# A change to a kernel

A Trainium2 kernel in raw Bass. Each change is traced through the code before it is run; then its result is given, and at the end why.

## The inputs

From the reference program:

~~~python
kernel_name = 'mk_prb_d1_jaxref_r8_ec47f4'
_drawn_inputs = setup_inputs
def setup_inputs(seed: int=0):
    np.random.seed(seed)
    _w = jnp.asarray
    def _L0_attn_setup():
        import jax, jax.numpy as jnp
        import numpy as np
        import math
        N_HEADS = 16
        def _rope_cache(seq_len, head_dim, dtype):
            half = head_dim // 2
            inv_freq = 1.0 / 10000.0 ** (jnp.arange(half, dtype=jnp.float32) / half)
            t = jnp.arange(seq_len, dtype=jnp.float32)
            freqs = jnp.einsum('t,f->tf', t, inv_freq)
            cos = jnp.repeat(jnp.cos(freqs), 2, axis=-1).astype(dtype)
            sin = jnp.repeat(jnp.sin(freqs), 2, axis=-1).astype(dtype)
            return (cos, sin)
        def _rotate_half(x):
            x1 = x[..., ::2]
            x2 = x[..., 1::2]
            return jnp.stack((-x2, x1), axis=-1).reshape(x.shape)
        key = jax.random.key(seed)
        ks = jax.random.split(key, 5)
        B, T, D = (2, 256, 256)
        s = 1.0 / math.sqrt(D)
        return {'x': jax.random.normal(ks[0], (B, T, D), dtype=jnp.float32), 'Wq': jax.random.normal(ks[1], (D, D), dtype=jnp.float32) * s, 'Wk': jax.random.normal(ks[2], (D, D), dtype=jnp.float32) * s, 'Wv': jax.random.normal(ks[3], (D, D), dtype=jnp.float32) * s, 'Wo': jax.random.normal(ks[4], (D, D), dtype=jnp.float32) * s}
    _L0_attn_in = _L0_attn_setup()
    def _L0_ffn_setup():
        import jax, jax.numpy as jnp
        import numpy as np
        BF16 = jnp.bfloat16
        E4M3 = jnp.float8_e4m3fn
        FEATURES = 256
        HIDDEN = 1024
        B, S = (4, 256)
        def _qdot(x, w, out_dtype=BF16):
            return jnp.dot(x.astype(E4M3), w.astype(E4M3), preferred_element_type=out_dtype)
        key = jax.random.key(seed)
        k1, k2, k3 = jax.random.split(key, 3)
        x = jax.random.normal(k1, (B, S, FEATURES), dtype=BF16)
        w_gating = jax.random.normal(k2, (2, FEATURES, HIDDEN), dtype=jnp.float32) / np.sqrt(FEATURES)
        w_linear = jax.random.normal(k3, (HIDDEN, FEATURES), dtype=jnp.float32) / np.sqrt(HIDDEN)
        return {'x': x, 'w_gating': w_gating, 'w_linear': w_linear}
    _L0_ffn_in = _L0_ffn_setup()
    _d = {'L0_attn_x': _L0_attn_in['x'], 'L0_attn_Wq': _L0_attn_in['Wq'], 'L0_attn_Wk': _L0_attn_in['Wk'], 'L0_attn_Wv': _L0_attn_in['Wv'], 'L0_attn_Wo': _L0_attn_in['Wo'], 'L0_ffn_w_gating': _L0_ffn_in['w_gating'], 'L0_ffn_w_linear': _L0_ffn_in['w_linear']}
    _x0 = _d['L0_attn_x']
    _d['L0_attn_x'] = jax.random.normal(jax.random.fold_in(jax.random.key(seed), 1), (4, 512, 256), dtype=_x0.dtype)
    del _x0
    return _d
def setup_inputs(seed=0):
    import zlib
    import numpy as np
    out = dict(_drawn_inputs(seed))
    spreads = {}
    factors = {}
    for name, (base, spread) in spreads.items():
        noise = np.random.default_rng([zlib.crc32(name.encode()), seed]).standard_normal(out[name].shape)
        drawn = base * np.exp(spread * noise) if base else spread * noise
        out[name] = jnp.asarray(drawn.astype(out[name].dtype))
    for name, factor in factors.items():
        out[name] = (out[name] * factor).astype(out[name].dtype)
    return out
~~~

## The kernel

This version passes the check below. Parts that the changes do not touch are left out, as marked.

~~~python
from contextlib import ExitStack
import numpy as np
import concourse.bass as bass
from concourse import mybir
ALU = mybir.AluOpType
ACT = mybir.ActivationFunctionType
AX = mybir.AxisListType
F32, F32R, BF16 = mybir.dt.float32, mybir.dt.float32r, mybir.dt.bfloat16
FP8, U16, U32 = mybir.dt.float8e4, mybir.dt.uint16, mybir.dt.uint32
P = 128
B, T, D = 4, 512, 256
H, HD = 16, 16
F = 1024
TT = T // P
C = D // P
FM = F // P
HG = 4
G = H // HG
MROW = 4 * HD
SCALE = HD ** -0.5
EPS = 1e-5
NEG = -1e30
ROUND = 1.5 * 2.0 ** 20
TINY = 2.0 ** -6
ROUND_B = 1.5 * 2.0 ** 4
HALF = 64
ROWS = 3 * HD
MROWS = ROWS + 2
PAIRS = [(3, 0, 1), (3, 1, 1), (2, 0, 1), (2, 1, 1), (1, 0, 2), (0, 0, 2)]
NP = len(PAIRS)
NX = 2 * NP
STEPS = B * G
TILE_EXPS = ((3, 4), (2, 8), (1, 10), (0, 12))
EARLY = 2 * (TT - 1)
LAST_UNITS = ((1,), (2,), (3,), (4, 5))
PARTS = ((0, 0), (0, 1), (1, 0))
def width(tile):
    return P * (tile + 1)
def build(nc, x, wq, wk, wv, wo, w_gating, w_linear, rope, out):
    with ExitStack() as ctx:
        def sb(name, shape, dt=F32, at=ctx):
            return at.enter_context(nc.sbuf_tensor(name, shape, dt))
        def sem(name):
            return ctx.enter_context(nc.semaphore(name))
        q_scr = nc.dram_tensor("q_scr", [B, C, 8, 3, HD, T], F32, kind="Internal").ap()
        k_scr = nc.dram_tensor("k_scr", [B, C, 8, 3, HD, T], F32, kind="Internal").ap()
        res = sb("res", [P, B * TT, D])
        v_all = sb("v_all", [P, B * C, TT, P])
        w_qkv = [sb(f"w_qkv_{part}", [P, C, 3 * D], F32R) for part in "hl"]
        w_o = [sb(f"w_o_{part}", [P, C, D], F32R) for part in "hl"]
        w_gu8 = sb("w_gu8", [P, 2, C, F], BF16)
        w_dn8 = sb("w_dn8", [P, FM, D], BF16)
        ident = sb("ident", [P, P])
        mask_b = sb("mask_b", [P, P], BF16)
        pick_b = sb("pick_b", [P, 3 * HALF], BF16)
        rope_sb = sb("rope_sb", [P, TT, 32])
        q_st, k_st = [sb("q_st0", [P, 2, T], F32R)], [sb("k_st0", [P, 2, T], F32R)]
        with ExitStack() as prep:
            w_gu = [sb(f"w_raw_gu{n}", [P, C, F], at=prep) for n in range(2)]
            w_dn = sb("w_raw_dn", [P, FM, D], at=prep)
            w_raw = sb("w_raw", [P, 4 * C, D], at=prep)
            w_mag = sb("w_mag", [P, 2, F], at=prep)
            w_big = sb("w_big", [P, 2, F], at=prep)
        q_st += [sb(f"q_st{g}", [P, 2, T], F32R) for g in range(1, G)]
        k_st += [sb(f"k_st{g}", [P, 2, T], F32R) for g in range(1, G)]
        sb("spare", [P, 6 * 1024])
        stats = sb("stats", [P, TT, 6])
        mean_var = sb("mean_var", [P, TT, 2])
        rstd = sb("rstd", [P, TT])
        half = sb("half", [P, TT])
        offset = sb("offset", [P, TT])
        shift = sb("shift", [P, 1])
        warm = sb("warm", [P, 1])
        v_st = [sb(f"v_st{n}", [P, TT, HG, 32]) for n in range(2)]
        m_t = sb("m_t", [2 * HG * TT, P], F32R)
        m_neg = [sb(f"m_neg{n}", [P, HG, TT]) for n in range(2)]
        m_parts = [sb(f"m_parts{n}", [P, 2, HG, TT], F32R) for n in range(2)]
        denom = [sb(f"denom{n}", [P, TT, HG]) for n in range(2)]
        with ExitStack() as pa:
            act8 = sb("act8", [P, FM, T], BF16, at=pa)
            xn = sb("xn", [P, TT, D], at=pa)
            hl = sb("hl", [P, 2, 4, T], F32R, at=pa)
            xn_t = [sb(f"xn_t_{part}", [P, C, T], F32R, at=pa) for part in "hl"]
            xn_8 = sb("xn_8", [P, C, T], FP8, at=pa)
            xn_t8 = sb("xn_t8", [P, C, T], BF16, at=pa)
            rot1 = [sb(f"rot1_{n}", [P, 2 * D], at=pa) for n in range(2)]
            rot2 = [sb(f"rot2_{n}", [P, 2 * D], at=pa) for n in range(2)]
            qk = [sb(f"qk{n}", [P, 2 * D], at=pa) for n in range(2)]
            gate = [sb(f"gate{n}", [P, 2, T], BF16, at=pa) for n in range(2)]
            up = [sb(f"up{n}", [P, 2, T], BF16, at=pa) for n in range(2)]
            prod = sb("prod", [P, 2, T], BF16, at=pa)
            big = [sb(f"big{n}", [P, 2, T], BF16, at=pa) for n in range(2)]
            summed = [sb(f"summed{n}", [P, 2, T], BF16, at=pa) for n in range(2)]
        with ExitStack() as pb:
            attn = sb("attn", [P, C, TT, P], at=pb)
            attn_t = [sb(f"attn_t_{part}", [P, C, TT, P], F32R, at=pb) for part in "hl"]
            pv_sb = sb("pv_sb", [P, T], at=pb)
            probs = [{t: sb(f"probs{n}_{t}", [P, HG, width(t)], at=pb) for t in range(TT)}
                     for n in range(2)]
        def ps(name, shape):
            return ctx.enter_context(nc.psum_tensor(name, shape, F32))
# ... lines 102 to 108 left out
        PV_BANK = 6
        DOWN_BANK = (0, 1, 3, 2)
        LAST_DOWN_BANK = (4, 5, 6, 7)
        W_BANK = (0, 1, 2, 3)
# ... lines 113 to 121 left out
        s_xn, s_xt, s_xh, s_xl = sem("xn_ready"), sem("xn_turned"), sem("xn_t_hi_ready"), sem("xn_t_lo_ready")
        s_off = sem("ln_offset_ready")
        s_x8, s_xb = sem("xn_8_ready"), sem("xn_t8_ready")
        s_qkv, s_rot, s_ve = sem("qkv_done"), sem("rotary_products"), sem("v_copied")
        s_qk, s_qkt, s_hi, s_lo = sem("qk_ready"), sem("qk_turned"), sem("hi_ready"), sem("lo_ready")
        s_ga, s_up, s_gel, s_upc = sem("gate_done"), sem("up_done"), sem("gelu_done"), sem("up_copied")
        s_prod, s_pst = sem("product_done"), sem("rounding_step")
        s_a8, s_a8v = sem("act8_ready"), sem("act8_last_ready")
        s_down, s_res = sem("down_done"), sem("res_done")
        s_scr = sem("parts_stored")
        s_stk = [sem(f"stack_loaded{g}") for g in range(G)]
        s_ml = [sem(f"max_loaded{g}") for g in range(G)]
        s_e1, s_e1r = sem("early_s1_done"), sem("early_s1_reduced")
        s_pair, s_free = sem("pair_filled"), [sem("pair_x_free"), sem("pair_y_free")]
        s_mh, s_m = sem("max_hi_ready"), sem("max_parts_ready")
        s_mt, s_mte = sem("max_turned"), sem("max_turned_copied")
        s_s2, s_exp, s_sel = sem("s2_done"), sem("exp_done"), sem("probs_masked")
        s_vz, s_vs = sem("v_stack_set"), sem("v_stack_ready")
        s_pv, s_pve = sem("pv_done"), sem("pv_copied")
# ... lines 141 to 144 left out
        def w_chunk(n):
            return w_gu[n // 2][:, n % 2, :] if n < 4 else w_dn[:, 4 * (n - 4):4 * (n - 3), :].rearrange(
                "p m d -> p (m d)")
        def w8_chunk(n):
            return w_gu8[:, n // 2, n % 2, :] if n < 4 else w_dn8[:, 4 * (n - 4):4 * (n - 3), :].rearrange(
                "p m d -> p (m d)")
        out_t = out.rearrange("b (t p) d -> b p t d", p=P)
        block = ctx.enter_context(nc.Block())
        def offloaded(j, k):
            return j == B - 1 and k > 1
        pair_order = [("s1", 0, u) for u in range(EARLY // 2, NP)] + [("s1", 1, 0)]
        for k in range(TT):
            if k == 1:
                pair_order.append(("max", 0, 0))
            pair_order += [("s1", 1, u) for u in LAST_UNITS[k]]
        for n in range(-1, STEPS):
            for u in range(NP):
                if n + 3 < STEPS:
                    pair_order.append(("s1", n + 3, u))
                if u == 0 and n > 0 and n % G == 0:
                    pair_order.append(("turn", n // G - 1, 1))
                if u in (1, 2) and n > 0 and n % G == 0:
                    pair_order.append(("y", n // G - 1, u - 1))
                if u == 2 and n + 2 < STEPS:
                    pair_order.append(("max", n + 2, 0))
                if u == 3 and n >= 0 and n % G == G - 1:
                    pair_order.append(("turn", n // G, 0))
        pair_order += [("y", B - 1, 0), ("turn", B - 1, 1)]
        place = {key: at for at, key in enumerate(pair_order)}
        def buffer(*key):
            return place[key] % 2
        def earlier(*key):
            return place[key] // 2
        def filled(*key):
            return place[key] + 1
        @block.sync
        def _(sp):
            for s, credit in ((s_qkt, 2), (s_down, TT), (s_prod, 2), (s_a8, 1), (s_a8v, 1), (s_pst, 1),
                              (s_qk, 2), (s_lo, 1), (s_res, 3), (s_scr, 192)):
                sp.sem_inc(s, credit)
            xr = x.rearrange("b (t p) d -> p (b t) d", p=P)
            sp.dma_start(res[:, 0:TT, :], xr[:, 0:TT, :]).then_inc(s_x0, 16)
            def load_w(n, w):
                sp.dma_start(w_raw[:, C * n:C * n + C, :],
                             w.rearrange("(c p) i -> p c i", p=P)).then_inc(s_w[n], 16)
            sp.dma_start(w_gu[0][:, 0, :], w_gating[0, 0:P]).then_inc(s_gu[0], 16)
            for n, w in enumerate((wq, wk, wv)):
                load_w(n, w)
            sp.dma_start(w_gu[0][:, 1, :], w_gating[0, P:2 * P]).then_inc(s_gu[1], 16)
            sp.dma_start(w_gu[1][:], w_gating[1].rearrange("(c p) f -> p c f", p=P)).then_inc(s_gu[2], 16)
            sp.dma_start(rope_sb[:], rope).then_inc(s_rope, 16)
            load_w(3, wo)
            sp.dma_start(w_dn[:], w_linear.rearrange("(m p) d -> p m d", p=P)).then_inc(s_dn, 16)
            for b in range(1, B):
                sp.dma_start(res[:, b * TT:(b + 1) * TT, :], xr[:, b * TT:(b + 1) * TT, :]).then_inc(s_x, 16)
                sp.wait_ge(s_x, 16 * b)
            sp.wait_ge(s_low, 2)
            for n in range(6):
                sp.wait_ge(s_w8[n], 1)
            sp.wait_ge(s_wt, 4)
            for g in range(1, G):
                for o in (0, HALF):
                    sp.dma_start(k_st[g][o + ROWS:o + MROWS].bitcast(F32),
                                 k_st[0][o + ROWS:o + MROWS].bitcast(F32)).then_inc(s_fill, 16)
            sp.wait_ge(s_fill, 32 * (G - 1))
            def store_parts(i):
                sp.wait_ge(s_hi, TT * i + TT)
                sp.wait_ge(s_lo, TT * i + TT + 1)
                for c in range(C):
                    for slot, part in ((0, 0), (1, 1), (2, 0)):
                        sp.dma_start(q_scr[i, c, :, slot], hl[:, part, c, :].bitcast(F32)).then_inc(s_scr, 16)
                    for slot, part in ((0, 0), (1, 0), (2, 1)):
                        sp.dma_start(k_scr[i, c, :, slot], hl[:, part, C + c, :].bitcast(F32)).then_inc(s_scr, 16)
                sp.wait_ge(s_scr, 192 * i + 384)
            def load_stacks(i, g):
                c, h0 = g // 2, HG * (g % 2)
                for o in range(2):
                    heads = slice(h0 + 2 * o, h0 + 2 * o + 2)
                    part = slice(HALF * o, HALF * o + ROWS)
                    sp.dma_start(q_st[g][part].bitcast(F32),
                                 q_scr[i, c, heads].rearrange("h a d t -> (a d) h t")).then_inc(s_stk[g], 16)
                    sp.dma_start(k_st[g][part].bitcast(F32),
                                 k_scr[i, c, heads].rearrange("h a d t -> (a d) h t")).then_inc(s_stk[g], 16)
            def store_max(n):
                g = n % G
                sp.wait_ge(s_free[buffer("max", n, 0)], earlier("max", n, 0) + 1)
                for a in range(2):
                    for o in range(2):
                        r = HALF * o + ROWS + a
                        row = q_st[g][r:r + 1].bitcast(F32).rearrange("r h (t q) -> r (h t) q", t=TT)
                        m = 16 * a + 8 * o
                        sp.dma_start(row, m_t[m:m + 8, :].bitcast(F32)).then_inc(s_ml[g], 16)
            def store_y(i):
                if i == B - 1:
                    sp.wait_ge(s_ye, 2)
                else:
                    for k in range(2):
                        sp.wait_ge(s_free[buffer("y", i, k)], earlier("y", i, k) + 1)
                sp.dma_start(out_t[bass.ds(i, 1)].rearrange("b p t d -> (b p) t d"),
                             res[:, bass.ds(TT * i, TT), :]).then_inc(s_out, 16)
            for i in range(B - 2):
                store_parts(i)
            for g in range(G):
                load_stacks(0, g)
            store_parts(B - 2)
            store_parts(B - 1)
            store_max(0)
            store_max(1)
            for n in range(STEPS):
                i, g = n // G, n % G
                if i + 1 < B:
                    sp.wait_ge(s_s2, NX * (n + 1))
                    load_stacks(i + 1, g)
                if n + 2 < STEPS:
                    store_max(n + 2)
                if i > 0 and g == 0:
                    store_y(i - 1)
            store_y(B - 1)
            sp.wait_ge(s_out, 16 * B)
        @block.gpsimd
        def _(pool):
# ... lines 266 to 273 left out
            pool.wait_ge(s_cpool, 4)
            for n, o in enumerate((0, HALF)):
                pool.affine_select(mask_b[o:o + HALF], mask_b[o:o + HALF], [[-1, P]], ALU.is_ge, NEG,
                                   base=0, channel_multiplier=1).then_inc(s_const, 1)
                pool.wait_ge(s_const, 2 * n + 1)
                pool.affine_select(pick_b[o:o + HALF], pick_b[o:o + HALF], [[-1, 3 * HALF]], ALU.not_equal, 1.0,
                                   base=HALF, channel_multiplier=1).then_inc(s_const, 1)
                pool.wait_ge(s_const, 2 * n + 2)
            def rstds(j):
# ... lines 283 to 292 left out
            pool.wait_ge(s_rstd, 1)
            for n, o in enumerate((0, HALF)):
                pool.memset(k_st[0][o + 32:o + HALF].bitcast(F32), 1.0).then_inc(s_low, 1)
                pool.wait_ge(s_low, n + 1)
            for n in range(2):
# ... lines 298 to 302 left out
            def w_round(n):
                pool.wait_ge(s_wsum, n + 1)
                pool.tensor_tensor(w8_chunk(n), w_chunk(n), w_big[:, n % 2, :], ALU.subtract).then_inc(s_w8[n], 1)
            def add_qk(j, k):
                pool.wait_ge(s_rot, TT * j + k + 1)
                pool.wait_ge(s_qkt, TT * j + k + 1)
                pool.tensor_tensor(qk[k % 2][:], rot1[k % 2][:], rot2[k % 2][:], ALU.add).then_inc(s_qk, 1)
            def body(i, last=False):
                for k in range(TT):
                    if k + 1 < TT:
                        add_qk(i, k + 1)
                        if k == 0 and not last:
                            rstds(i + 1)
                    if offloaded(i, k):
                        pool.wait_ge(s_pst, 3 * (TT * i + k) + 3)
                        pool.tensor_tensor(summed[k % 2][:], prod[:], big[k % 2][:], ALU.add).then_inc(s_pst, 1)
                    if k + 1 < TT or offloaded(i, k):
                        pool.wait_ge(s_pst, 3 * (TT * i + k) + 4)
                        pool.wait_ge(s_down, TT * i + TT)
                        pool.tensor_tensor(act8[:, 2 * k:2 * k + 2, :], summed[k % 2][:], big[k % 2][:],
                                           ALU.subtract).then_inc(s_a8 if k + 1 < TT else s_a8v, 1)
                if not last:
                    add_qk(i + 1, 0)
# ... lines 326 to 333 left out
            def load_v(i, g):
                src = v_all[:, bass.ds(C * i + g // 2, 1), :, 64 * (g % 2):64 * (g % 2) + 64]
                pool.tensor_copy(v_st[g % 2][:, :, :, 0:HD],
                                 src.rearrange("p o t (h d) -> p (o t) h d", h=HG)).then_inc(s_vs, 1)
            def select(n):
                for tile, exps in TILE_EXPS:
                    pool.wait_ge(s_exp, NX * n + exps)
                    diag = probs[n % 2][tile][:, :, 0:P]
                    pool.affine_select(diag, diag, [[0, HG], [1, P]], ALU.is_ge, 0.0,
                                       base=0, channel_multiplier=-1).then_inc(s_sel, 1)
# ... lines 344 to 352 left out
        def _(act):
# ... lines 354 to 362 left out
            def turned_w(n):
                act.wait_ge(s_wt, n + 1)
                dst = w_qkv[0][:, :, n * D:(n + 1) * D] if n < 3 else w_o[0][:]
                act.copy(dst, bank[W_BANK[n]].rearrange("p (c o) -> p c o", c=C)).then_inc(s_wh, 1)
            def turned_xn(j):
                act.wait_ge(s_xt, j + 1)
                for c in range(C):
                    act.copy(xn_t[0][:, c], pair_g[:, c]).then_inc(s_xh, 1)
            def eight_bits(j):
                for c in range(C):
                    act.wait_ge(s_xl, C * j + c + 1)
                    act.activation(xn_8[:, c], pair_g[:, c], ACT.Copy, saturate=False).then_inc(s_x8, 1)
                act.wait_ge(s_x8, C * j + C)
                act.copy(xn_t8[:], xn_8[:]).then_inc(s_xb, 1)
            def copy_v(j, k):
                act.wait_ge(s_qkv, TT * j + k + 1)
                act.copy(v_all[:, bass.ds(C * j, C), k, :],
                         bank[1][:, 0:D].rearrange("p (c f) -> p c f", c=C)).then_inc(s_ve, 1)
            def gelu(j, k):
                act.wait_ge(s_ga, TT * j + k + 1)
                act.wait_ge(s_prod, TT * j + k + 1)
                act.activation(gate[k % 2][:], pair_g[:], ACT.Gelu_apprx_tanh).then_inc(s_gel, 1)
                act.wait_ge(s_up, TT * j + k + 1)
                act.copy(up[k % 2][:], pair_u[:]).then_inc(s_upc, 1)
            act.wait_ge(s_relu, 1)
            act.activation(warm[:], shift[:], ACT.Relu)
# ... lines 389 to 400 left out
            gelu(0, 0)
            def layernorm(j):
                act.wait_ge(s_off, 2 * j)
                for k in range(TT):
                    act.activation(xn[:, k:k + 1, :], res[:, bass.ds(TT * j + k, 1), :], ACT.Identity,
                                   bias=offset[:, k:k + 1], scale=rstd[:, k:k + 1]).then_inc(s_xn, 1)
            def body(i, last=False):
                def hi(k):
                    act.wait_ge(s_qkt, TT * i + k + 3)
                    act.wait_ge(s_scr, 192 * i + 192)
                    act.copy(hl[:, 0, :, k * P:(k + 1) * P],
                             bank[2].rearrange("p (c t) -> p c t", c=4)).then_inc(s_hi, 1)
                for k in range(TT):
                    if k > 0:
                        gelu(i, k)
                    if k == 2 and not last:
                        layernorm(i + 1)
                    if k + 1 < TT:
                        copy_v(i, k + 1)
                    elif not last:
                        turned_xn(i + 1)
                    hi(k)
                if not last:
                    eight_bits(i + 1)
                    copy_v(i + 1, 0)
                    gelu(i + 1, 0)
# ... lines 427 to 429 left out
            def turned_max(n):
                b = buffer("max", n, 0)
                act.wait_ge(s_pair, filled("max", n, 0))
                act.copy(m_t[:], pair[b][0:2 * HG * TT, 0, 0:P]).then_inc(s_free[b], 1)
            def turned_attn(i, c):
                act.wait_ge(s_pair, filled("turn", i, c))
                act.copy(attn_t[0][:, c], pair[buffer("turn", i, c)][:, 0, :].rearrange(
                    "p (t q) -> p t q", t=TT)).then_inc(s_ate, 1)
            def copy_pv(n):
                act.wait_ge(s_pv, n + 1)
                act.copy(pv_sb[:], bank[PV_BANK]).then_inc(s_pve, 1)
            turned_max(0)
            for n in range(-1, STEPS):
                for u in range(NP):
                    if n + 1 < STEPS:
                        tile, p, nh = PAIRS[u]
                        w = width(tile)
                        for o in range(2):
                            v = NX * (n + 1) + 2 * u + o
                            act.wait_ge(s_s2, v + 1)
                            act.activation(probs[(n + 1) % 2][tile][:, 2 * o + p:2 * o + p + nh, :],
                                           bank[S2_BANK[v % 3]][:, 0:nh * w].rearrange("p (h q) -> p h q", h=nh),
                                           ACT.Exp, scale=SCALE).then_inc(s_exp, 1)
                    if u == 0 and n > 0 and n % G == 0:
                        turned_attn(n // G - 1, 1)
                    if u == 2 and n + 2 < STEPS:
                        turned_max(n + 2)
                    if u == 3 and n >= 0:
                        copy_pv(n)
                    if u == 3 and n >= 0 and n % G == G - 1:
                        turned_attn(n // G, 0)
            turned_attn(B - 1, 1)
        @block.vector
        def _(dve):
            def layer_stats(j):
                if j == 0:
                    dve.wait_ge(s_x0, 16)
                else:
                    dve.wait_ge(s_x, 16 * j)
                for k in range(TT):
                    dve.bn_stats(stats[:, k:k + 1, :], res[:, bass.ds(TT * j + k, 1), :]).then_inc(s_stat0, 1)
                dve.wait_ge(s_stat0, TT * j + TT)
                for k in range(TT):
                    dve.bn_aggr(mean_var[:, k, :], stats[:, k, :]).then_inc(s_stat, 1)
            def layernorm_first():
                dve.wait_ge(s_rstd, 1)
                for k in range(TT):
                    dve.tensor_scalar(xn[:, k, :], res[:, k, :], mean_var[:, k, 0:1], rstd[:, k:k + 1],
                                      ALU.subtract, ALU.mult).then_inc(s_xn, 1)
            def turned_xn(j):
                for c in range(C):
                    dve.wait_ge(s_xh, C * j + c + 1)
                    dve.tensor_tensor(xn_t[1][:, c], pair_g[:, c], xn_t[0][:, c].bitcast(F32),
                                      ALU.subtract).then_inc(s_xl, 1)
            def turned_w(n):
                dve.wait_ge(s_wh, n + 1)
                k = slice(n * D, (n + 1) * D) if n < 3 else slice(0, D)
                hi, lo = w_qkv if n < 3 else w_o
                dve.tensor_tensor(lo[:, :, k], bank[W_BANK[n]].rearrange("p (c o) -> p c o", c=C),
                                  hi[:, :, k].bitcast(F32), ALU.subtract).then_inc(s_wl, 1)
            def w_magnitude(n):
                dve.wait_ge(s_gu[min(n, 2)] if n < 4 else s_dn, 16)
                if n >= 2:
                    dve.wait_ge(s_wbig, n - 1)
                dve.tensor_scalar(w_mag[:, n % 2, :].bitcast(U32), w_chunk(n).bitcast(U32), 0x7F800000, None,
                                  ALU.bitwise_and).then_inc(s_wmag, 1)
            def w_sum(n):
                dve.wait_ge(s_wbig, n + 1)
                dve.tensor_tensor(w_chunk(n), w_chunk(n), w_big[:, n % 2, :], ALU.add).then_inc(s_wsum, 1)
# ... lines 499 to 515 left out
            dve.wait_ge(s_rope, 16)
            def rope_part(k, lo, n):
                return rope_sb[:, k, lo:lo + n].unsqueeze(1).broadcast_to([P, 2 * H, n])
            def rotary(j, k):
                dve.wait_ge(s_qkv, TT * j + k + 1)
                dve.wait_ge(s_qk, TT * j + k + 1)
                src = bank[0].rearrange("p (h d) -> p h d", h=2 * H)
                pairs = bank[0].rearrange("p (h e o) -> p h e o", h=2 * H, o=2)
# ... lines 524 to 529 left out
            def add_down(i, k, banks=DOWN_BANK):
                dve.wait_ge(s_down, TT * i + k + 5)
                t = bass.ds(TT * i + k, 1)
                dve.tensor_tensor(res[:, t, :], bank[banks[k]][:, 0:D].unsqueeze(1), res[:, t, :],
                                  ALU.add).then_inc(s_res, 1)
            def early_max(e):
                tile, p, _ = PAIRS[e // 2]
# ... lines 537 to 540 left out
            def reduce_max(n, u):
                tile, p, nh = PAIRS[u]
                w, b = width(tile), buffer("s1", n, u)
                dve.wait_ge(s_pair, filled("s1", n, u))
                heads = m_neg[n % 2][:].rearrange("p (o h) t -> p o h t", o=2)[:, :, p:p + nh, tile]
                scores = pair[b][:, :, 0:nh * w].rearrange("p o (h k) -> p o h k", h=nh)
                dve.tensor_reduce(heads, scores, AX.X, ALU.max, negate=True).then_inc(s_free[b], 1)
            def split_max(n):
# ... lines 549 to 557 left out
                dve.tensor_tensor(parts[:, 1], m_neg[n % 2][:], parts[:, 0].bitcast(F32),
                                  ALU.subtract).then_inc(s_m, 1)
            def product(j, k, between=lambda: None):
                o, step = k % 2, 3 * (TT * j + k)
                dve.wait_ge(s_upc, TT * j + k + 1)
                dve.wait_ge(s_gel, TT * j + k + 1)
                dve.wait_ge(s_pst, step + 1)
                dve.tensor_tensor(prod[:], up[o][:], gate[o][:], ALU.mult).then_inc(s_prod, 1)
                dve.wait_ge(s_prod, TT * j + k + 3)
                if k != 1:
                    dve.wait_ge(s_a8, 3 * j + max(1, k))
                else:
                    dve.wait_ge(s_a8v, j + 1)
                dve.tensor_scalar(big[o][:].bitcast(U16), prod[:].bitcast(U16), 0x7F80, None,
                                  ALU.bitwise_and).then_inc(s_pst, 1)
                between()
                dve.wait_ge(s_pst, step + 2)
                dve.tensor_scalar(big[o][:], big[o][:], TINY, ROUND_B, ALU.max, ALU.mult).then_inc(s_pst, 1)
                dve.wait_ge(s_pst, step + 3)
                if offloaded(j, k):
                    return
                dve.tensor_tensor(summed[o][:], prod[:], big[o][:], ALU.add).then_inc(s_pst, 1)
                if k + 1 == TT:
                    dve.wait_ge(s_pst, step + 4)
                    dve.wait_ge(s_down, TT * j + TT)
                    dve.tensor_tensor(act8[:, 2 * k:2 * k + 2, :], summed[o][:], big[o][:],
                                      ALU.subtract).then_inc(s_a8v, 1)
            def body(i, last=False):
                def lo(k):
                    dve.wait_ge(s_hi, TT * i + k + 1)
                    dve.tensor_tensor(hl[:, 1, :, k * P:(k + 1) * P],
                                      bank[2].rearrange("p (c t) -> p c t", c=4),
                                      hl[:, 0, :, k * P:(k + 1) * P].bitcast(F32),
                                      ALU.subtract).then_inc(s_lo, 1)
                for k in range(TT):
                    if last and k > 0:
                        early_max(2 * k - 1)
                    if k + 1 < TT:
                        rotary(i, k + 1)
                        if last:
                            early_max(2 * k)
                    elif not last:
                        turned_xn(i + 1)
                    if k == 0 and not last:
                        layer_stats(i + 1)
                    if 0 < k < TT - 1:
                        product(i, k, lambda k=k: lo(k))
                    elif k:
                        product(i, k)
                        lo(k)
                    else:
                        lo(k)
                if last:
                    for u in range(EARLY // 2, NP):
                        reduce_max(0, u)
                    split_max(0)
                    reduce_max(1, 0)
                    for k in range(TT):
                        add_down(i, k, LAST_DOWN_BANK)
                        for u in LAST_UNITS[k]:
                            reduce_max(1, u)
                    split_max(1)
                else:
                    rotary(i + 1, 0)
                    add_down(i, 0)
                    add_down(i, 1)
                    product(i + 1, 0)
                    add_down(i, 2)
                    add_down(i, 3)
# ... lines 627 to 629 left out
            w_sum(5)
            product(0, 0)
            for i in range(B - 1):
                body(i)
# ... lines 634 to 645 left out
            def turned_attn(i, c):
                b = buffer("turn", i, c)
                dve.wait_ge(s_ate, C * i + c + 1)
                dve.tensor_tensor(attn_t[1][:, c], pair[b][:, 0, :].rearrange("p (t q) -> p t q", t=TT),
                                  attn_t[0][:, c].bitcast(F32), ALU.subtract).then_inc(s_free[b], 1)
            def add_attention(i, k):
                b = buffer("y", i, k)
                dve.wait_ge(s_pair, filled("y", i, k))
                t = slice(TT * i + 2 * k, TT * i + 2 * k + 2)
                dve.tensor_tensor(res[:, t, :], pair[b][:, 0, :].rearrange("p (t d) -> p t d", t=2),
                                  res[:, t, :], ALU.add).then_inc(s_free[b], 1)
            for n in range(-1, STEPS):
                for u in range(NP):
                    if n + 3 < STEPS:
                        reduce_max(n + 3, u)
                    if u == 0 and n > 0 and n % G == 0:
                        turned_attn(n // G - 1, 1)
                    if u in (1, 2) and n > 0 and n % G == 0:
                        add_attention(n // G - 1, u - 1)
                    if u == 4 and n >= 0 and n % G == G - 1:
                        turned_attn(n // G, 0)
                    if u == 4 and n >= 0:
                        normalise(n)
                if n + 3 < STEPS:
                    split_max(n + 3)
            turned_attn(B - 1, 1)
            for o in range(2):
                dve.wait_ge(s_y, o + 1)
# ... lines 674 to 677 left out
        def _(pe):
# ... lines 679 to 694 left out
            def qkv(j, k):
# ... lines 696 to 700 left out
                if k == 1:
                    pe.wait_ge(s_res, TT * j + 1)
                for c in range(C):
                    for n, (a, b) in enumerate(PARTS):
# ... lines 705 to 709 left out
            def early_s1(e):
                tile, p, _ = PAIRS[e // 2]
                w, part = width(tile), slice(HALF * (e % 2), HALF * (e % 2) + ROWS)
                if e:
                    pe.wait_ge(s_e1r, e)
                pe.matmul(bank[3][:, 0:w], q_st[0][part, p, tile * P:(tile + 1) * P], k_st[0][part, p, 0:w],
                          start=True, stop=False, skip_group_check=True)
                mask(bank[3][:, w - P:w].unsqueeze(1), e % 2).then_inc(s_e1, 1)
            def mask(diag, o):
                rows = slice(HALF * o, HALF * o + HALF)
                n = diag.shape[1]
                pe.matmul(diag, pick_b[rows, HALF:3 * HALF], mask_b[rows, 0:P].unsqueeze(1).broadcast_to([HALF, n, P]),
                          start=False, stop=False, skip_group_check=True)
                return pe.matmul(diag[:, :, HALF:P], pick_b[rows, 0:P],
                                 mask_b[rows, 0:HALF].unsqueeze(1).broadcast_to([HALF, n, HALF]),
                                 start=False, stop=True, skip_group_check=True)
            def s1_room(n, u):
                if earlier("s1", n, u):
                    pe.wait_ge(s_free[buffer("s1", n, u)], earlier("s1", n, u))
# ... lines 729 to 747 left out
            def turn_max(n):
                b, at = buffer("max", n, 0), earlier("max", n, 0)
                pe.wait_ge(s_m, n + 1)
                if at:
                    pe.wait_ge(s_free[b], at)
                pe.transpose(pair[b][0:2 * HG * TT, 0, 0:P],
                             m_parts[n % 2][:].bitcast(F32).rearrange("p a h t -> p (a h t)"),
                             ident[:]).then_inc(s_pair, 1)
# ... lines 756 to 762 left out
            def gate_up(j, k):
# ... lines 764 to 768 left out
                for w, (pair, s) in enumerate(((pair_g, s_ga), (pair_u, s_up))):
# ... lines 770 to 774 left out
                    done.then_inc(s, 1)
            def body(i, last=False):
                def turn_qk(k):
                    pe.wait_ge(s_qk, TT * i + k + 3)
                    pe.wait_ge(s_lo, TT * i + k + 1)
                    if k == 0:
                        pe.wait_ge(s_res, TT * i + 3)
                    for c in range(4):
                        done = pe.transpose(bank[2][:, c * P:(c + 1) * P], qk[k % 2][:, c * P:(c + 1) * P],
                                            ident[:])
                    done.then_inc(s_qkt, 1)
                if last:
                    pe.wait_ge(s_stk[0], 64)
                for k in range(TT):
                    if k > 0:
                        gate_up(i, k)
                        if last:
                            early_s1(2 * k - 1)
                    if k + 1 < TT:
                        qkv(i, k + 1)
                    elif not last:
                        pe.wait_ge(s_gel, TT * i + TT)
                        turn_xn(i + 1)
                    if last and k == 0:
                        pe.wait_ge(s_res, TT * i + 2)
                    if last and k + 1 < TT:
                        early_s1(2 * k)
                    turn_qk(k)
                if last:
                    pe.wait_ge(s_ve, TT * B)
                    pe.wait_ge(s_rot, TT * B)
                    s1(0, EARLY // 2)
                    pe.wait_ge(s_lo, TT * B + 1)
                    pe.wait_ge(s_e1r, EARLY)
                    for u in range(EARLY // 2 + 1, NP):
                        s1(0, u)
                    pe.wait_ge(s_stk[1], 64)
                    s1(1, 0)
                else:
                    qkv(i + 1, 0)
                    gate_up(i + 1, 0)
                    pe.wait_ge(s_rot, TT * i + TT + 1)
                    pe.wait_ge(s_ve, TT * i + TT + 1)
                    pe.wait_ge(s_lo, TT * i + TT + 1)
                for n in (4, 5):
                    pe.wait_ge(s_w8[n], 1)
                pe.wait_ge(s_a8, 3 * i + 4)
                if last:
                    for k in range(TT):
                        down(i, k, LAST_DOWN_BANK)
                        if k == 1:
                            turn_max(0)
                        for u in LAST_UNITS[k]:
                            s1(1, u)
                else:
                    for k in range(TT):
                        down(i, k)
# ... lines 832 to 844 left out
            def s2_room(n, u, o):
                v = NX * n + 2 * u + o
                if v >= 3:
                    pe.wait_ge(s_exp, v - 2)
# ... lines 849 to 857 left out
            def scores(n, u):
                more, s2s = n + 3 < STEPS, n + 1 < STEPS
                if more:
                    s1_room(n + 3, u)
                for o in range(2):
                    if s2s:
                        s2_room(n + 1, u, o)
                    for hh in range(PAIRS[u][2]):
                        if s2s:
                            s2_half(n + 1, u, o, hh)
                        if more:
                            s1_half(n + 3, u, 1 - o, hh)
                if more:
                    s1_masks(n + 3, u)
            def pv(n, tile):
                j = TT - 1 - tile
                pe.wait_ge(s_sel, TT * n + j + 1)
                if j == 0:
                    pe.wait_ge(s_vs, n + 1)
                    if n:
                        pe.wait_ge(s_norm, n)
                for h in range(HG):
                    last = pe.matmul(bank[PV_BANK][32 * h:32 * h + 32, j * P:T], v_st[n % 2][:, j, h, :],
                                     probs[n % 2][tile][:, h, :], start=(j == 0), stop=(j == TT - 1))
                if j == TT - 1:
                    last.then_inc(s_pv, 1)
            def turn_pv(n):
                pe.wait_ge(s_pve, n + 1)
                for t in range(TT):
                    last = pe.transpose(bank[PV_BANK][:, t * P:(t + 1) * P], pv_sb[:, t * P:(t + 1) * P], ident[:])
                last.then_inc(s_ot, 1)
            def turn_attn(i, c):
                b = buffer("turn", i, c)
                pe.wait_ge(s_norm, G * i + 2 * c + 2)
                pe.wait_ge(s_free[b], earlier("turn", i, c))
                for t in range(TT):
                    last = pe.transpose(pair[b][:, 0, t * P:(t + 1) * P], attn[:, c, t, :], ident[:])
                last.then_inc(s_pair, 1)
            def turned(i, c):
                pe.wait_ge(s_free[buffer("turn", i, c)], earlier("turn", i, c) + 1)
            def project(dst, t, c, first, last):
                for n, (a, b) in enumerate(PARTS):
                    done = pe.matmul(dst, attn_t[a][:, c, t, :], w_o[b][:, c, :], start=(first and n == 0),
                                     stop=(last and n == C), skip_group_check=True)
                return done
            def project_pair(i, k):
                b = buffer("y", i, k)
                pe.wait_ge(s_free[b], earlier("y", i, k))
                for o in range(2):
                    for c in range(C):
                        done = project(pair[b][:, 0, D * o:D * o + D], 2 * k + o, c, o + c == 0, c == C - 1)
                done.then_inc(s_pair, 1)
            pe.wait_ge(s_res, TT * B + 3)
            for n in range(-1, STEPS):
                i, g = n // G, n % G
                if n + 3 < STEPS:
                    pe.wait_ge(s_stk[(n + 3) % G], 64 * ((n + 3) // G) + 64)
                if n + 1 < STEPS:
                    pe.wait_ge(s_ml[(n + 1) % G], 64 * ((n + 1) // G) + 64)
                for u in range(NP):
                    scores(n, u)
                    if u == 0 and n > 0 and g == 0:
                        turn_attn(i - 1, 1)
                    if n >= 0:
                        for tile in {0: (3,), 1: (2,), 2: (1, 0)}.get(u, ()):
                            pv(n, tile)
                    if u in (1, 2) and n > 0 and g == 0:
                        if u == 1:
                            turned(i - 1, 0)
                            turned(i - 1, 1)
                        project_pair(i - 1, u - 1)
                    if u == 2 and n + 2 < STEPS:
                        turn_max(n + 2)
                    if u == 3 and n >= 0 and g == G - 1:
                        turn_attn(i, 0)
                    if u == 4 and n >= 0:
                        turn_pv(n)
            turned(B - 1, 0)
            b = buffer("y", B - 1, 0)
            pe.wait_ge(s_free[b], earlier("y", B - 1, 0))
            for t in range(TT):
                done = project(pair[b][:, t // 2, D * (t % 2):D * (t % 2) + D], t, 0, t % 2 == 0, False)
            done.then_inc(s_pair, 1)
            turn_attn(B - 1, 1)
            turned(B - 1, 1)
            for t in range(TT):
                done = project(pair[b][:, t // 2, D * (t % 2):D * (t % 2) + D], t, 1, False, True)
                if t % 2:
                    done.then_inc(s_y, 1)
def rotary_table():
    half = HD // 2
    inv_freq = np.float32(1.0) / np.float32(10000.0) ** (np.arange(half, dtype=np.float32) / np.float32(half))
    angle = np.arange(T, dtype=np.float32)[:, None] * inv_freq.astype(np.float32)[None, :]
    cos, sin = np.cos(angle), np.sin(angle)
    table = np.concatenate([np.repeat(cos, 2, axis=1), -sin, sin], axis=1).astype(np.float32)
    return np.ascontiguousarray(table.reshape(TT, P, 32).transpose(1, 0, 2))
_INS = ["L0_attn_x", "L0_attn_Wq", "L0_attn_Wk", "L0_attn_Wv", "L0_attn_Wo", "L0_ffn_w_gating", "L0_ffn_w_linear"]
def kernel(**inputs):
    import concourse.bacc as bacc
    from concourse.bass_utils import run_bass_kernel_spmd
    nc = bacc.Bacc("TRN2", target_bir_lowering=False, num_devices=1)
    arrays, args = {}, []
    for name in _INS:
        arrays[name] = np.ascontiguousarray(inputs[name])
    arrays["rotary_table"] = rotary_table()
    for name, a in arrays.items():
        args.append(nc.dram_tensor(name, a.shape, mybir.dt.from_np(a.dtype), kind="ExternalInput").ap())
    args.append(nc.dram_tensor("out", (B, T, D), F32, kind="ExternalOutput").ap())
    build(nc, *args)
    return run_bass_kernel_spmd(nc, [arrays], core_ids=[0]).results[0]["out"]
~~~

## The check

Each version is built for the chip and then run in the instruction-level simulator with its race detector on. The run must end, and the outputs must be finite and agree with the reference within bounds. A version can fail by a data race, a semaphore race, a deadlock, NaN or inf, wrong values, a read of memory that it has not written, or a refusal by the build. The simulator fills memory that was never written with NaN and refuses most reads of bytes that still belong to an earlier tile. The race detector takes semaphore waits and drains, with what follows from them, as order. Queue order serves between TensorE's matmuls and transposes, except in the row-tile case below; on another engine it does not order a compute instruction's write after an earlier compute instruction's read, whatever the distance. It also counts as data races, when nothing orders them, two engines on one PSUM bank and 32-partition quadrant, reads included; two matmuls from different row tiles of one tiling mode into one bank and quadrant; and two Pool instructions in which different Q7 cores both read or both write the same 16 partitions, the cores being counted from each operand's start partition. A wait on an engine's compute instruction covers its earlier compute instructions. Most reads of SBUF or PSUM bytes last written under another tensor's name are refused, padding included.

## Change 1, to the kernel above

~~~diff
--- before.py
+++ after.py
@@ -63,7 +63,8 @@
             w_big = sb("w_big", [P, 2, F], at=prep)
         q_st += [sb(f"q_st{g}", [P, 2, T], F32R) for g in range(1, G)]
         k_st += [sb(f"k_st{g}", [P, 2, T], F32R) for g in range(1, G)]
-        sb("spare", [P, 6 * 1024])
+        hl1 = sb("hl1", [P, 2, 4, T], F32R)
+        sb("spare", [P, 2 * 1024])
         stats = sb("stats", [P, TT, 6])
         mean_var = sb("mean_var", [P, TT, 2])
         rstd = sb("rstd", [P, TT])
@@ -79,7 +80,7 @@
         with ExitStack() as pa:
             act8 = sb("act8", [P, FM, T], BF16, at=pa)
             xn = sb("xn", [P, TT, D], at=pa)
-            hl = sb("hl", [P, 2, 4, T], F32R, at=pa)
+            hl = [sb("hl0", [P, 2, 4, T], F32R, at=pa), hl1]
             xn_t = [sb(f"xn_t_{part}", [P, C, T], F32R, at=pa) for part in "hl"]
             xn_8 = sb("xn_8", [P, C, T], FP8, at=pa)
             xn_t8 = sb("xn_t8", [P, C, T], BF16, at=pa)
@@ -128,7 +129,7 @@
         s_prod, s_pst = sem("product_done"), sem("rounding_step")
         s_a8, s_a8v = sem("act8_ready"), sem("act8_last_ready")
         s_down, s_res = sem("down_done"), sem("res_done")
-        s_scr = sem("parts_stored")
+        s_scr = [sem(f"parts_stored{b}") for b in range(B)]
         s_stk = [sem(f"stack_loaded{g}") for g in range(G)]
         s_ml = [sem(f"max_loaded{g}") for g in range(G)]
         s_e1, s_e1r = sem("early_s1_done"), sem("early_s1_reduced")
@@ -163,9 +164,9 @@
                     pair_order.append(("s1", n + 3, u))
                 if u == 0 and n > 0 and n % G == 0:
                     pair_order.append(("turn", n // G - 1, 1))
-                if u in (1, 2) and n > 0 and n % G == 0:
-                    pair_order.append(("y", n // G - 1, u - 1))
-                if u == 2 and n + 2 < STEPS:
+                if u in (2, 3) and n > 0 and n % G == 0:
+                    pair_order.append(("y", n // G - 1, u - 2))
+                if u == 1 and n + 2 < STEPS:
                     pair_order.append(("max", n + 2, 0))
                 if u == 3 and n >= 0 and n % G == G - 1:
                     pair_order.append(("turn", n // G, 0))
@@ -180,7 +181,7 @@
         @block.sync
         def _(sp):
             for s, credit in ((s_qkt, 2), (s_down, TT), (s_prod, 2), (s_a8, 1), (s_a8v, 1), (s_pst, 1),
-                              (s_qk, 2), (s_lo, 1), (s_res, 3), (s_scr, 192)):
+                              (s_qk, 2), (s_lo, 1), (s_res, 3)):
                 sp.sem_inc(s, credit)
             xr = x.rearrange("b (t p) d -> p (b t) d", p=P)
             sp.dma_start(res[:, 0:TT, :], xr[:, 0:TT, :]).then_inc(s_x0, 16)
@@ -212,11 +213,12 @@
                 sp.wait_ge(s_lo, TT * i + TT + 1)
                 for c in range(C):
                     for slot, part in ((0, 0), (1, 1), (2, 0)):
-                        sp.dma_start(q_scr[i, c, :, slot], hl[:, part, c, :].bitcast(F32)).then_inc(s_scr, 16)
+                        sp.dma_start(q_scr[i, c, :, slot], hl[i % 2][:, part, c, :].bitcast(F32)).then_inc(s_scr[i], 16)
                     for slot, part in ((0, 0), (1, 0), (2, 1)):
-                        sp.dma_start(k_scr[i, c, :, slot], hl[:, part, C + c, :].bitcast(F32)).then_inc(s_scr, 16)
-                sp.wait_ge(s_scr, 192 * i + 384)
+                        sp.dma_start(k_scr[i, c, :, slot],
+                                     hl[i % 2][:, part, C + c, :].bitcast(F32)).then_inc(s_scr[i], 16)
             def load_stacks(i, g):
+                sp.wait_ge(s_scr[i], 192)
                 c, h0 = g // 2, HG * (g % 2)
                 for o in range(2):
                     heads = slice(h0 + 2 * o, h0 + 2 * o + 2)
@@ -228,12 +230,9 @@
             def store_max(n):
                 g = n % G
                 sp.wait_ge(s_free[buffer("max", n, 0)], earlier("max", n, 0) + 1)
+                rows = q_st[g][:].bitcast(F32).rearrange("(o r) h (t q) -> r o (h t) q", o=2, t=TT)
                 for a in range(2):
-                    for o in range(2):
-                        r = HALF * o + ROWS + a
-                        row = q_st[g][r:r + 1].bitcast(F32).rearrange("r h (t q) -> r (h t) q", t=TT)
-                        m = 16 * a + 8 * o
-                        sp.dma_start(row, m_t[m:m + 8, :].bitcast(F32)).then_inc(s_ml[g], 16)
+                    sp.dma_start(rows[ROWS + a], m_t[16 * a:16 * a + 16, :].bitcast(F32)).then_inc(s_ml[g], 16)
             def store_y(i):
                 if i == B - 1:
                     sp.wait_ge(s_ye, 2)
@@ -242,12 +241,11 @@
                         sp.wait_ge(s_free[buffer("y", i, k)], earlier("y", i, k) + 1)
                 sp.dma_start(out_t[bass.ds(i, 1)].rearrange("b p t d -> (b p) t d"),
                              res[:, bass.ds(TT * i, TT), :]).then_inc(s_out, 16)
-            for i in range(B - 2):
-                store_parts(i)
+            store_parts(0)
             for g in range(G):
                 load_stacks(0, g)
-            store_parts(B - 2)
-            store_parts(B - 1)
+            for i in range(1, B):
+                store_parts(i)
             store_max(0)
             store_max(1)
             for n in range(STEPS):
@@ -407,8 +405,9 @@
             def body(i, last=False):
                 def hi(k):
                     act.wait_ge(s_qkt, TT * i + k + 3)
-                    act.wait_ge(s_scr, 192 * i + 192)
-                    act.copy(hl[:, 0, :, k * P:(k + 1) * P],
+                    if i >= 2:
+                        act.wait_ge(s_scr[i - 2], 192)
+                    act.copy(hl[i % 2][:, 0, :, k * P:(k + 1) * P],
                              bank[2].rearrange("p (c t) -> p c t", c=4)).then_inc(s_hi, 1)
                 for k in range(TT):
                     if k > 0:
@@ -452,7 +451,7 @@
                                            ACT.Exp, scale=SCALE).then_inc(s_exp, 1)
                     if u == 0 and n > 0 and n % G == 0:
                         turned_attn(n // G - 1, 1)
-                    if u == 2 and n + 2 < STEPS:
+                    if u == 1 and n + 2 < STEPS:
                         turned_max(n + 2)
                     if u == 3 and n >= 0:
                         copy_pv(n)
@@ -585,9 +584,9 @@
             def body(i, last=False):
                 def lo(k):
                     dve.wait_ge(s_hi, TT * i + k + 1)
-                    dve.tensor_tensor(hl[:, 1, :, k * P:(k + 1) * P],
+                    dve.tensor_tensor(hl[i % 2][:, 1, :, k * P:(k + 1) * P],
                                       bank[2].rearrange("p (c t) -> p c t", c=4),
-                                      hl[:, 0, :, k * P:(k + 1) * P].bitcast(F32),
+                                      hl[i % 2][:, 0, :, k * P:(k + 1) * P].bitcast(F32),
                                       ALU.subtract).then_inc(s_lo, 1)
                 for k in range(TT):
                     if last and k > 0:
@@ -602,6 +601,9 @@
                         layer_stats(i + 1)
                     if 0 < k < TT - 1:
                         product(i, k, lambda k=k: lo(k))
+                    elif k and last:
+                        lo(k)
+                        product(i, k)
                     elif k:
                         product(i, k)
                         lo(k)
@@ -660,8 +662,8 @@
                         reduce_max(n + 3, u)
                     if u == 0 and n > 0 and n % G == 0:
                         turned_attn(n // G - 1, 1)
-                    if u in (1, 2) and n > 0 and n % G == 0:
-                        add_attention(n // G - 1, u - 1)
+                    if u in (2, 3) and n > 0 and n % G == 0:
+                        add_attention(n // G - 1, u - 2)
                     if u == 4 and n >= 0 and n % G == G - 1:
                         turned_attn(n // G, 0)
                     if u == 4 and n >= 0:
@@ -913,7 +915,7 @@
                 if n + 3 < STEPS:
                     pe.wait_ge(s_stk[(n + 3) % G], 64 * ((n + 3) // G) + 64)
                 if n + 1 < STEPS:
-                    pe.wait_ge(s_ml[(n + 1) % G], 64 * ((n + 1) // G) + 64)
+                    pe.wait_ge(s_ml[(n + 1) % G], 32 * ((n + 1) // G) + 32)
                 for u in range(NP):
                     scores(n, u)
                     if u == 0 and n > 0 and g == 0:
@@ -921,12 +923,12 @@
                     if n >= 0:
                         for tile in {0: (3,), 1: (2,), 2: (1, 0)}.get(u, ()):
                             pv(n, tile)
-                    if u in (1, 2) and n > 0 and g == 0:
-                        if u == 1:
+                    if u in (2, 3) and n > 0 and g == 0:
+                        if u == 2:
                             turned(i - 1, 0)
                             turned(i - 1, 1)
-                        project_pair(i - 1, u - 1)
-                    if u == 2 and n + 2 < STEPS:
+                        project_pair(i - 1, u - 2)
+                    if u == 1 and n + 2 < STEPS:
                         turn_max(n + 2)
                     if u == 3 and n >= 0 and g == G - 1:
                         turn_attn(i, 0)
@@ -955,7 +957,7 @@
 def kernel(**inputs):
     import concourse.bacc as bacc
     from concourse.bass_utils import run_bass_kernel_spmd
-    nc = bacc.Bacc("TRN2", target_bir_lowering=False, num_devices=1)
+    nc = bacc.Bacc("TRN2", target_bir_lowering=False, num_devices=1, dynamic_dma_scratch_size=2048)
     arrays, args = {}, []
     for name in _INS:
         arrays[name] = np.ascontiguousarray(inputs[name])
~~~

### Trace

1. The diff, in order.
 - `hl1`: new, 2·4·512·4 = 16384 B per partition. `spare` goes from 24576 to 8192 B.
 - `hl` becomes a pair: `hl0` in `pa`, and `hl1`.
 - `s_scr` becomes one semaphore per batch; its 192 credit goes.
 - `pair_order`: "max" moves to u = 1, "y" to u = 2 and 3. ACT, DVE and PE follow.
 - `store_parts` writes from `hl[i % 2]` and loses its closing wait. `load_stacks` gains `sp.wait_ge(s_scr[i], 192)`.
 - `store_max` issues two DMAs instead of four; PE waits for 32 per step.
 - SP start order: parts 0, stacks 0, then parts 1 to 3.
 - `hi` waits for `s_scr[i - 2]` when i >= 2; `lo` uses the pair.
 - In the last body at k = 3, `lo` goes before `product`.
 - The builder gets `dynamic_dma_scratch_size=2048`.

2. Space. 16384 + 8192 = 24576, so `spare` plus `hl1` fill what `spare` filled. `hl0` keeps the size of the old `hl`. No growth; that closes.

3. What lies under `hl1`? The `prep` tensors run: `w_raw_gu` 0–16384, `w_raw_dn` –24576, `w_raw` –32768, `w_mag` –40960, `w_big` –49152. The later q and k stacks take 0–24576, so `hl1` takes 24576–40960, over `w_raw` and `w_mag`. Its first write is `hi` in body 1. ACT's `turned_w` has waited `s_wt` up to 4, after the PE read `w_raw`. `w_mag` is turned into `w_big` by left-out lines (w_constant); `w_sum(5)` waits `s_wbig` 6 on DVE, and the `s_rot`, `s_qk`, `s_qkt` chain follows it before `hi` of body 1. Each body writes both parts at all four k before a store reads them. Nothing stale is read under this name.

4. Reuse of `hl` during the projections. Twelve DMAs of 16 make 192 on `s_scr[i]`. Body 2 writes `hl0` after `act.wait_ge(s_scr[0], 192)`; body 3 writes `hl1` after `s_scr[1]` is 192. DVE's `lo` waits `s_hi`, so it inherits that order. Bodies 0 and 1 have no earlier reader. Each semaphore belongs to one batch, so no other batch's increments can meet a wait. The rewrites close.

5. Scratch reads. `load_stacks(i, g)` waits `s_scr[i]` 192 before reading `q_scr[i]` and `k_scr[i]`, so DRAM order holds. Stacks 0 now load earlier, over `w_raw_gu` and `w_raw_dn`; SP has already passed the six `s_w8` waits, `s_wt` 4 and the fill, so those bytes are free.

6. `store_max`. With o = 2, r = 64, `rows[48 + a]` is [2, 8, 128], dim 0 stepping 64 partitions. Source rows 16a to 16a + 15 are o-major, 8 each, matching the old `m = 16 * a + 8 * o`. Partitions come from dim 0 only, as the DMA rules require. The count is 2·16 = 32, matching `32 * ((n + 1) // G) + 32`. `m_t` is rewritten for n + 2 only after PE passed the `s_ml` wait for n + 1. Values and counts agree.

7. Pair order. For n = 4: s1(7,0), turn(0,1), s1(7,1), max 6, s1(7,2), y(0,0), s1(7,3), y(0,1). PE: scores, turn_attn, pv at u 0; scores, pv, turn_max at u 1; scores, pv, project at u 2; scores, project at u 3. The same sequence. DVE frees s1, turn, s1, s1, y, s1, y, and ACT frees max at u 1. At n = -1, max 1 comes after s1(2,1) and needs `split_max(1)`, done in the last body. `turned` at u 2 waits frees made at or before u 0. At the end nothing moves. No cycle.

8. Last body, k = 3. DVE `lo(3)` needs `s_hi` 16. ACT runs gelu(3,3), whose `s_prod` 16 with credit 2 needs 14 products, then `hi(3)`, needing 16 transposes. `turn_qk(3)` needs `s_lo` 16, credit 1, so 15 earlier `lo`. None needs `product(3, 3)`. No deadlock here.

9. What did the removed `sp.wait_ge(s_scr, 192 * i + 384)` also order? `pa` and `pb` are opened at the same stack level, so their tensors share bytes.
 - pa: `act8` 0–8192, `xn` –12288, `hl0` 12288–28672.
 - pb: `attn` –4096, `attn_t` –12288, `pv_sb` –14336, then `probs0` for tiles 0 to 3: –16384, –20480, –26624, –34816.
 So `probs0_3` head 0 (2048 B from 26624) is exactly `hl0[:, 1, 3, :]`, and tiles 0 to 2 lie wholly on `hl0`.

10. Who still reads `hl0` then? Batch 2, the last even batch: `store_parts(2)`'s last DMA is `k_scr[2, 1, :, 2]` from `hl[0][:, 1, 3, :]`. ACT's first Exp of step 0 writes `probs[0][3]` head 0 at n = -1, u = 0, after `act.wait_ge(s_s2, 1)`.
 Is `s_scr[2]` waited before that? `hi` waits only `s_scr[0]` and `s_scr[1]`. Its only printed wait is in `load_stacks(2, g)`, first reached at SP's n = 4, after `s_s2` 60. Left-out lines are the same in both versions, and the old scalar `s_scr` is now a list, so no working wait on `s_scr[2]` can stand in them.

11. Could another wait cover it? PE waits `s_ml[0]` 32 before step 0's scores, and `store_max(0)` is issued after `store_parts(3)`. The DMA page of the Trainium skill says completion is not FIFO per issuing engine, and that a later DMA's full count says nothing about an earlier one's other engines. By its rule for k, the stores (128 against 8) run on 8 engines and `store_max` (2 against 16) on 2, so most of the store's engines are unrelated to that semaphore. Before the change, SP's wait came before `store_max(0)`, which led through `s_ml[0]` and `s_s2` to ACT; that path is gone. The DMA read and the Exp write remain unordered, as does `copy_pv(0)` into `pv_sb`.

12. Other points. Batch 3 uses `hl1`, which `pb` does not cover, so its missing wait harms nothing. The smaller DMA scratch concerns Pool-issued DMAs; none is printed, and the left-out Pool lines are not guessed at.

13. Weighing. In time the batch 2 stores should finish well before step 0, so values would likely come out right; but the detector takes semaphore waits and drains, with what follows from them, as order, not time. The forecast is a data race between the `store_parts(2)` reads of `hl0` and ACT's Exp write of `probs0`. The doubt left is whether the detector credits queue order between SP's DMAs.

Verdict before the run: it fails with a data race (chance of passing: 24 in 100).

### Result

The version was refused by the build.

~~~text
AssertionError: Cannot rearrange SBTensorHandle or PSumTensorHandle across different partitions
  line 968, in kernel: build(nc, *args)
  line 181, in build: @block.sync
  line 249, in _: store_max(0)
  line 233, in store_max: rows = q_st[g][:].bitcast(F32).rearrange("(o r) h (t q) -> r o (h t) q", o=2, t=TT)
~~~

## Trying a fix

The message refuses line 233, reached from store_max(0): `rearrange("(o r) h (t q) -> r o (h t) q", o=2, t=TT)` splits the 128 partitions of `q_st[g]` into o and r and makes r the leading dimension. An SBUF handle may not be rearranged across partitions. Step 6 checked only the resulting shape and passed it. The new `rows` line set the fault off. A repair must take each row by a partition slice, as the old four DMAs did, and PE must count 4·16 = 64 per step again. No other printed SBUF rearrange splits partitions. Steps 9 to 11 also stand: batch 2's reads of `hl0` have no wait before `probs0` is written. ACT writes those bytes, so a wait for `s_scr[B - 2]` there is direct.

~~~diff
--- before.py
+++ after.py
@@ -231,7 +231,10 @@
                 g = n % G
                 sp.wait_ge(s_free[buffer("max", n, 0)], earlier("max", n, 0) + 1)
-                rows = q_st[g][:].bitcast(F32).rearrange("(o r) h (t q) -> r o (h t) q", o=2, t=TT)
                 for a in range(2):
-                    sp.dma_start(rows[ROWS + a], m_t[16 * a:16 * a + 16, :].bitcast(F32)).then_inc(s_ml[g], 16)
+                    for o in range(2):
+                        r = HALF * o + ROWS + a
+                        row = q_st[g][r:r + 1].bitcast(F32).rearrange("r h (t q) -> r (h t) q", t=TT)
+                        m = 16 * a + 8 * o
+                        sp.dma_start(row, m_t[m:m + 8, :].bitcast(F32)).then_inc(s_ml[g], 16)
             def store_y(i):
                 if i == B - 1:
@@ -438,4 +441,5 @@
                 act.wait_ge(s_pv, n + 1)
                 act.copy(pv_sb[:], bank[PV_BANK]).then_inc(s_pve, 1)
+            act.wait_ge(s_scr[B - 2], 192)
             turned_max(0)
             for n in range(-1, STEPS):
@@ -916,5 +920,5 @@
                     pe.wait_ge(s_stk[(n + 3) % G], 64 * ((n + 3) // G) + 64)
                 if n + 1 < STEPS:
-                    pe.wait_ge(s_ml[(n + 1) % G], 32 * ((n + 1) // G) + 32)
+                    pe.wait_ge(s_ml[(n + 1) % G], 64 * ((n + 1) // G) + 64)
                 for u in range(NP):
                     scores(n, u)
~~~

Slices of one partition built before, and four DMAs of 16 meet the wait for 64. ACT's wait for 192 on `s_scr[2]` precedes every Exp and `copy_pv`; SP issues those twelve stores without needing `turned_max(0)`, so no cycle forms. Batch 3 uses `hl1`, outside `pb`. The remaining risk lies in left-out lines, the shared bytes under `hl1`, the moved pair order and the smaller DMA scratch, none of which has yet been run. Passing is the likelier outcome. Chance of passing: 83 in 100.

The patched version passed the check.

The run confirms that this patch passes; it was not run on a chip. The row slices cure the refusal at the price of the merge into two DMAs. No run tested the `s_scr[B - 2]` wait alone, so the race stays unproven. The wait also holds `turned_max(0)`; placed after that line it would still precede every Exp. "Must" is too strong for row slices: the message refuses the rearrange, not a slice of several partitions.

## Why change 1 failed

The deciding rule comes from the message: an SBUF or PSUM handle may not be rearranged across partitions, whatever a later index would leave. The passing kernel rearranged only `h (t q)` and left the partition dim whole.

For the second fault, a write over bytes that an issued DMA still reads needs a wait that those reads are ordered before. The wait on that DMA's completion is the direct one. Within one queue of one DMA engine a later packet's write also comes after an earlier packet's read, but nothing orders them across engines. The old closing wait in `store_parts` gave it. No run reached that race.

On a chip. The build refuses this version, so no program exists and nothing reaches a chip.

The trace in hindsight. Step 6 went wrong. It wrote "Partitions come from dim 0 only", judging the slice after indexing, although the intermediate view has to be built first. The DMA page of the Trainium skill warns of an SBUF tensor viewed as `(k p) f -> p k f`, the same kind of split, and the printed kernel was a hint: its rearranges of on-chip tensors leave the partition dim whole.

Steps 9 to 11 found a missing order between the `store_parts(2)` reads of `hl0` and the Exp writes to `probs0`. The patched version has a wait that closes it. That fault is likely real, but it comes after the build, so step 13 ranked it first wrongly. Step 11's engine count for `store_max` assumed an access pattern that never got built.

To carry over. To carry over to raw Bass: when a change rearranges an SBUF or PSUM handle, check the rearrange string itself: if it splits or moves the partition dim, this builder refuses it, whatever a later index would leave.
